# A change to a kernel

A Trainium2 kernel in raw Bass. Each change is traced through the code before it is run; then its result is given, and at the end why.

## The inputs

From the reference program:

~~~python
kernel_name = 'mk_gnn_preln_d2_gnn_r32_623a99'
~~~

The reference program's inputs, by name, type and shape:

~~~text
x: float32 [3125, 64]
src: int32 [103125]
dst: int32 [103125]
edge_attr_64: float32 [103125, 64]
edge_weight: float32 [103125]
L0_gnn_We1: float32 [192, 64]
L0_gnn_be1: float32 [64]
L0_gnn_We2: float32 [64, 64]
L0_gnn_be2: float32 [64]
L0_gnn_We3: float32 [64, 64]
L0_gnn_be3: float32 [64]
L0_gnn_Wn1: float32 [128, 64]
L0_gnn_bn1: float32 [64]
L0_gnn_Wn2: float32 [64, 64]
L0_gnn_bn2: float32 [64]
L0_gnn_Wn3: float32 [64, 64]
L0_gnn_bn3: float32 [64]
L1_gnn_var_u: float32 [64, 8]
L1_gnn_var_c: float32 [8]
L1_gnn_var_w: float32 [8, 64, 64]
L1_gnn_var_b: float32 [64]
~~~

## The kernel

This version passes the check below. Parts that the changes do not touch are left out, as marked.

~~~python
from contextlib import ExitStack
import concourse.bass as bass
from concourse import mybir
F32 = mybir.dt.float32
I32 = mybir.dt.int32
BF16 = mybir.dt.bfloat16
ALU = mybir.AluOpType
ACT = mybir.ActivationFunctionType
AX_X = mybir.AxisListType.X
N = 3125
E = 103125
D = 64
M = 8
P = 125
NB = N // P
NT = E // P
TG = 3
NG = NT // TG
GE = TG * P
PAIRS = NG // 2
TRASH = N
ROWS = N + P
IC = 75
NIC = NT // IC
DC = D + 1
ZC = M * D
RB = 4
TURNS = NG // RB
WG = 64
WT = 16
CB = 4
NCH = -(-NB // CB)
CW = CB * P
EPS = 1e-5
ROUND = 1.5 * 2.0 ** 23
PARTS = 3
TW = 256
def chunk_blocks(c):
    return range(c * CB, min(NB, c * CB + CB))
def chunk_cols(c):
    return c * CW, min(N, c * CW + CW)
def build_gnn(nc, a, out):
    tA = nc.dram_tensor("table_src", (N, D), F32, kind="Internal").ap()
    tB = nc.dram_tensor("table_dst", (N, D), F32, kind="Internal").ap()
    tU = nc.dram_tensor("table_logit_src", (N, M), F32, kind="Internal").ap()
    tV = nc.dram_tensor("table_logit_dst", (N, M), F32, kind="Internal").ap()
    tZ = nc.dram_tensor("table_value_dst", (N * M, D), F32, kind="Internal").ap()
    tLo = nc.dram_tensor("sources_mod_p", (E,), BF16, kind="Internal").ap()
    tZrow = tZ.rearrange("(n m) f -> n (m f)", m=M)
    sum0 = [nc.dram_tensor(f"sum0_{q}", (ROWS, DC), F32, kind="Internal").ap() for q in range(TG)]
    sum1 = [nc.dram_tensor(f"sum1_{q}", (ROWS, D), F32, kind="Internal").ap() for q in range(TG)]
    with ExitStack() as ctx:
        def sb(name, shape, dt=F32):
            return ctx.enter_context(nc.sbuf_tensor(name, shape, dt))
        def sem(name):
            return ctx.enter_context(nc.semaphore(name))
        pair = [ctx.enter_context(nc.psum_tensor(f"banks{k}", [128, 1024], F32)) for k in range(4)]
        bank = [pair[k // 2][:, k % 2 * 512:(k % 2 + 1) * 512] for k in range(8)]
# ... lines 59 to 110 left out
        X = sb("X", [128, RB, TG, 2 * D])
        Y = sb("Y", [P, 2, TG, D])
        XT = sb("XT", [128, RB, GE])
        H1 = sb("H1", [DC, RB, GE])
        H2 = sb("H2", [P, RB, TG, DC])
        KB = sb("KB", [P, RB, GE], I32)
        S = sb("S", [P, RB, TG, P])
        SL = sb("SL", [P, 2, TG, P])
        dd = sb("dd", [P, 4, TG])
        C = sb("C", [P, 2, TG, DC])
        C1 = sb("C1", [P, RB, TG, D])
        slot_s = sb("slot_s", [P, RB, TG], I32)
        slot_d = sb("slot_d", [P, 2, TG], I32)
        slot_c = sb("slot_c", [P, RB, TG], I32)
        U = sb("U", [P, RB, TG, M])
        V = sb("V", [P, 2, TG, M])
        Z = sb("Z", [P, 2, TG, ZC])
        zero = Z[:].rearrange("p j q f -> p (j q f)")[:, 0:(NB + 1) * DC].rearrange("p (b f) -> p b f", f=DC)
        KBT = sb("KBT", [WG, RB, GE], I32)
        OT = sb("OT", [WG, RB, GE])
        BW = sb("BW", [WG, RB, D])
        VW = sb("VW", [WG, RB, M])
        L = sb("L", [P, RB, TG, M])
        EX = sb("EX", [P, RB, TG, M])
# ... lines 135 to 137 left out
        LOB = abf[:, 0:RB * GE // 2].bitcast(BF16).rearrange("p (j e) -> p j e", j=RB)
        TM = abf[:, RB * GE // 2:RB * GE // 2 + TG * NB * M].rearrange("p (q h m) -> p q h m", q=TG, m=M)
# ... lines 140 to 147 left out
        OLT = H2[:].rearrange("p j q f -> p (j q f)")[:, 0:RB * GE // 2].bitcast(BF16).rearrange(
            "p (j e) -> p j e", j=RB)
        HM = r8[:]
        flat = Z[:].rearrange("p j q f -> p (j q f)")
        at_oe, at_oh, at_end = RB * TG * WT * M, RB * TG * (WT * M + WG), RB * TG * (WT * M + WG + WT)
        Q = flat[:, 0:at_oe].rearrange("p (j q n m) -> p j q n m", j=RB, q=TG, m=M)
        OE = flat[:, at_oe:at_oh].rearrange("p (j q n) -> p j q n", j=RB, q=TG)
        OH = flat[:, at_oh:at_end].rearrange("p (j q n) -> p j q n", j=RB, q=TG)
        ZW = X[:, :, :, 0:D]
        R = XT
# ... lines 158 to 192 left out
        lo_load = [sem(f"lo_load{j}") for j in range(RB)]
        u_HM, u_log, u_max, u_sum, u_rec, u_scale, u_head, u_OH = (
            sem(f"u_{n}") for n in ("HM", "log", "max", "sum", "rec", "scale", "head", "OH"))
        u_OLT, u_cand, u_TM, u_sel = sem("u_OLT"), sem("u_cand"), sem("u_TM"), sem("u_sel")
        u_OT, u_V, u_S, u_L, u_EX, u_Q, u_R, u_RS, u_C, u_CS = (
            sem(f"u_{n}") for n in ("OT", "V", "S", "L", "EX", "Q", "R", "RS", "C", "CS"))
        slots_ready = [sem(f"slots_ready{l}") for l in range(2)]
# ... lines 200 to 210 left out
            def __init__(self):
                self.n, self.at = 0, {}
            def add(self, *names):
                for name in names:
                    self.n += 1
                    self.at[name] = self.n
        dv, ac, pe_ = Steps(), Steps(), Steps()
        dv.add("rawf", "hi1", "hi2", "hi3", "lo", "ones0", "ones2", "onesH1", "onesH2", "neg_u", "pads", "padd", "w_ex")
        for k in range(6):
            dv.add(("turned", k), ("turned_f", k))
        dv.add("sh1", "sh2", "sh3")
        dv.add("mean", "xc", "sq", "var", "rstd", "norm", "relu")
        for c in range(NCH):
            dv.add(("ab", c))
        for c in range(NCH):
            dv.add(("agg", c))
        for c in range(NCH):
            dv.add(("x1", c))
        dv.add("mean'", "xc'", "sq'", "var'", "rstd'", "norm'", "relu'")
        for b in range(NB):
            dv.add(("z", b), ("u", b))
        dv.add("u1", "r1", "u2", "r2", "u3", "y01", "y012", "yx", "y")
        ac.add("std")
        for c in range(NCH):
            ac.add(("hT", c))
        for c in range(NCH):
            ac.add(("g1", c))
        for c in range(NCH):
            ac.add(("g2", c))
        ac.add("std'")
        for c in range(NCH):
            ac.add(("h'T", c))
        for k in range(6):
            pe_.add(("turn", k))
        for c in range(NCH):
            pe_.add(("hT", c))
        for c in range(NCH):
            pe_.add(("ab", c))
        for s in ("agg", "g1", "g2", "x1"):
            for c in range(NCH):
                pe_.add((s, c))
        for c in range(NCH):
            pe_.add(("h'T", c))
        for b in range(NB):
            pe_.add(("z", b))
        def done_dve(eng, name):
            eng.wait_ge(dve_step, dv.at[name])
        def done_act(eng, name):
            eng.wait_ge(act_step, ac.at[name])
        def done_pe(eng, name):
            eng.wait_ge(pe_step, pe_.at[name])
        DEPTH = 4
        def over_groups(eng, body):
            for s in range(2 * RB):
                body(s // RB, s % RB)
            with eng.Fori(2, TURNS) as t:
                for j in range(RB):
                    body(t, j)
            for s in range(TURNS * RB, NG + DEPTH):
                body(s // RB, s % RB)
        def back(step, t, j, k):
            jk = (j - k) % RB
            tk = t + (j - k - jk) // RB
            if not isinstance(t, int) or 0 <= RB * tk + jk < NG:
                step(tk, jk)
        def done(eng, counter, t, j, k=0):
            g = RB * t + j - k
            if not isinstance(t, int) or g >= 0:
                eng.wait_ge(counter, g + 1)
        def load_flag(eng):
            eng.wait_ge(flag_ready, 1)
            return eng.value_load(flag_i[0:1, 0:1], min_val=0, max_val=1)
        edge_in = a["edge_attr_64"]
        nodes = "(b p) f -> p b f"
        VAT = 256
        WIN_SPAN = 20
        WL = 19
        block = ctx.enter_context(nc.Block())
        @block.sync
        def _(sp):
            sp.dma_start(rawi[:, 0], a["src"].rearrange("(c q p) -> q c p", q=IC, p=P)).then_inc(idx_in, 16)
            sp.dma_start(rawi[:, 1], a["dst"].rearrange("(c q p) -> q c p", q=IC, p=P)).then_inc(idx_in, 16)
            sp.dma_start(raw[:, 2], a["edge_weight"].rearrange("(c q p) -> q c p", q=IC, p=P)).then_inc(idx_in, 16)
            sp.dma_start(x[:], a["x"].rearrange(nodes, p=P)).then_inc(x_in, 16)
            We1 = a["L0_gnn_We1"]
            loads = [
                (w_ex[0:D, :], We1[0:D, :]),
                (w_ab[0:D, 0:D], We1[D:2 * D, :]),
                (w_ab[0:D, D:2 * D], We1[2 * D:3 * D, :]),
                (w_ab[D:DC, 0:D], a["L0_gnn_be1"].unsqueeze(0)),
                (w2[0:D, :], a["L0_gnn_We2"]), (w2[D:DC, :], a["L0_gnn_be2"].unsqueeze(0)),
                (w3[0:D, :], a["L0_gnn_We3"]), (w3[D:DC, :], a["L0_gnn_be3"].unsqueeze(0)),
                (wn1h[0:D, :], a["L0_gnn_Wn1"][0:D, :]), (wn1h[D:DC, :], a["L0_gnn_bn1"].unsqueeze(0)),
                (wn1a[:], a["L0_gnn_Wn1"][D:2 * D, :]),
                (wn2[0:D, :], a["L0_gnn_Wn2"]), (wn2[D:DC, :], a["L0_gnn_bn2"].unsqueeze(0)),
                (wn3[0:D, :], a["L0_gnn_Wn3"]), (wn3[D:DC, :], a["L0_gnn_bn3"].unsqueeze(0)),
                (w_z[:], a["L1_gnn_var_w"].rearrange("m c d -> c m d")),
                (w_u[0:D, M:2 * M], a["L1_gnn_var_u"]), (w_u[D:DC, M:2 * M], a["L1_gnn_var_c"].unsqueeze(0)),
                (vb[:], a["L1_gnn_var_b"].partition_broadcast(P)),
            ]
            sp.wait_ge(pool_memset, 1)
            for dst, src in loads:
                sp.dma_start(dst, src).then_inc(weights_in, 16)
            for q in range(TG):
                sp.dma_start(sum0[q].rearrange(nodes, p=P), zero).then_inc(zero_out, 16)
                sp.dma_start(sum1[q].rearrange(nodes, p=P), zero[:, :, 0:D]).then_inc(zero_out, 16)
            done_dve(sp, "lo")
            sp.dma_start(tLo.rearrange("(c q p) -> q c p", q=IC, p=P), lo_bf).then_inc(lo_out, 16)
            done_dve(sp, ("ab", NCH - 1))
            sp.dma_start(tA.rearrange(nodes, p=P), ab[:, :, 0:D]).then_inc(table_out, 16)
            sp.dma_start(tB.rearrange(nodes, p=P), ab[:, :, D:2 * D]).then_inc(table_out, 16)
            flag_ = load_flag(sp)
            with sp.If(flag_):
                def rows0w(t, j):
                    g = RB * t + j
                    done(sp, f_T, t, j, RB)
                    sp.dma_start(X[0:P, j, :, 0:D], edge_in[bass.ds(g * GE, GE), :].rearrange("(q p) f -> p q f", p=P)
                                 ).then_inc(x_load[j], 16)
                    done(sp, f_OT, t, j, RB)
                    sp.sem_inc(sp_go, 1)
                    sp.dma_start(KBT[:, j, :], a["dst"][bass.ds(g * GE, GE)].partition_broadcast(WG)
                                 ).then_inc(kbt_load[0][j], 16)
                    done(sp, f_h1, t, j, RB)
# ... lines 334 to 339 left out
                def rows0(i, j):
                    g = 2 * i + j
                    sp.wait_ge(pe_g[0], g * PE0 + P0_T)
                    sp.wait_ge(dve_g[0], g * DVE0 + D0_S)
                    sp.dma_start(X[0:P, j, :, 0:D], edge_in[bass.ds(g * GE, GE), :].rearrange("(q p) f -> p q f", p=P)
                                 ).then_inc(rows_in[0][j], 16)
                    sp.dma_start(KB[:, j, :], a["dst"][bass.ds(g * GE, GE)].partition_broadcast(P)
                                 ).then_inc(rows_in[0][j], 16)
# ... lines 348 to 362 left out
                def rows1w(t, j):
                    g = RB * t + j
                    done(sp, u_V, t, j, RB)
                    sp.sem_inc(sp_go, 1)
                    first = sp.value_load(base_gi[0:1, bass.ds(g, 1)], min_val=0, max_val=N - WG)
                    sp.dma_start(VW[:, j, :], tV[bass.ds(first, WG), :]).then_inc(bw_load[j], 16)
                    done(sp, u_C, t, j, RB)
                    sp.sem_inc(sp_go, 1)
                    for q in range(TG):
                        first = sp.value_load(base_ti[0:1, bass.ds(g * TG + q, 1)], min_val=0, max_val=N - WT)
                        sp.dma_start(ZW[:, j, q, :], tZ[bass.ds(first * M, WT * M), :]).then_inc(zw_load[j], 16)
# ... lines 374 to 378 left out
                def rows1(i, j):
                    g = 2 * i + j
                    sp.wait_ge(dve_g[1], g * DVE1 + D1_S)
                    sp.dma_start(KB[:, j, :], a["src"][bass.ds(g * GE, GE)].partition_broadcast(P)
                                 ).then_inc(rows_in[1][j], 16)
                with sp.Fori(0, PAIRS) as i:
                    rows1(i, 0)
                    rows1(i, 1)
                rows1(PAIRS, 0)
            for q in range(TG):
                sp.wait_ge(scat[1][q], 16 * NG)
            for q in range(TG):
                sp.dma_start(sm[:, q, :, 0:D], sum1[q][0:N, :].rearrange(nodes, p=P)).then_inc(sums1_in, 16)
            done_dve(sp, "y")
            sp.dma_start(out.rearrange(nodes, p=P), h[:]).then_inc(y_out, 16)
            sp.wait_ge(y_out, 16)
        @block.gpsimd
        def _(pool):
            pool.memset(w_ab[:], 0.0)
            pool.memset(w_u[:], 0.0)
            pool.memset(zero, 0.0).then_inc(pool_memset, 1)
            pool.memset(ident[:], 0.0).then_inc(const_ready, 1)
            pool.wait_ge(const_ready, 1)
            pool.affine_select(out=ident[:], in_=ident[:], compare_op=ALU.not_equal, fill=1.0, base=0,
                               pattern=[[-1, 128]], channel_multiplier=1).then_inc(const_ready, 1)
            pool.wait_ge(const_ready, 2)
            pool.memset(tri[:], 1.0).then_inc(const_ready, 1)
            pool.wait_ge(const_ready, 3)
            pool.affine_select(out=tri[:], in_=tri[:], compare_op=ALU.is_gt, fill=0.0, base=0,
                               pattern=[[-1, P]], channel_multiplier=1).then_inc(const_ready, 1)
            pool.iota(trash[:], [[0, 1]], base=TRASH, channel_multiplier=1,
                      allow_small_or_imprecise_dtypes=True).then_inc(const_ready, 1)
            pool.iota(part[:], [[0, 1]], base=0, channel_multiplier=1,
                      allow_small_or_imprecise_dtypes=True).then_inc(const_ready, 1)
            pool.iota(iota_g[:], [[1, WG]], base=0, channel_multiplier=0,
                      allow_small_or_imprecise_dtypes=True).then_inc(const_ready, 1)
            def gathers0w(t, j):
                done(pool, slots_ready[0], t, j)
                pool.sem_inc(pool_go, 1)
                for q in range(TG):
                    pool.indirect_dma_start(X[0:P, j, q, D:2 * D], None, tA,
                                            bass.IndirectOffsetOnAxis(ap=slot_s[:, j, q:q + 1], axis=0)
                                            ).then_inc(gat_a[0][j][q], 16)
            def scatters1w(t, j):
                done(pool, u_CS, t, j)
                for q in range(TG):
                    pool.wait_ge(scat[1][q], 16 * (RB * t + j))
                    pool.sem_inc(retired[1], 1)
                    pool.indirect_dma_start(sum1[q], bass.IndirectOffsetOnAxis(ap=slot_c[:, j, q:q + 1], axis=0),
                                            C1[:, j, q, :], None, compute_op=ALU.add).then_inc(scat[1][q], 16)
            def body1w(t, j):
                back(scatters1w, t, j, 4)
            def gathers(l, i, j):
                g = 2 * i + j
                pool.wait_ge(slots_ready[l], g + 1)
                pool.sem_inc(pool_go, 1)
                for q in range(TG):
                    to_a = X[0:P, j, q, D:2 * D] if l == 0 else U[:, j, q, :]
                    to_b = Y[:, j, q, :] if l == 0 else Z[:, j, q, :]
                    pool.indirect_dma_start(to_a, None, tA if l == 0 else tU,
                                            bass.IndirectOffsetOnAxis(ap=slot_s[:, j, q:q + 1], axis=0)
                                            ).then_inc(gat_a[l][j][q], 16)
                    pool.indirect_dma_start(to_b, None, tB if l == 0 else tZrow,
                                            bass.IndirectOffsetOnAxis(ap=slot_d[:, j, q:q + 1], axis=0)
                                            ).then_inc(gat_b[l][j][q], 16)
                    if l == 1:
                        pool.indirect_dma_start(V[:, j, q, :], None, tV,
                                                bass.IndirectOffsetOnAxis(ap=slot_d[:, j, q:q + 1], axis=0)
                                                ).then_inc(gat_v[j][q], 16)
            def scatters(l, i, j):
                g = 2 * i + j
                for q in range(TG):
                    pool.wait_ge(scat[l][q], 16 * g)
                    pool.sem_inc(retired[l], 1)
                pool.wait_ge(dve_g[l], g * (DVE0, DVE1)[l] + (D0_C, D1_C)[l] + 2 * (DVE0, DVE1)[l])
                pool.sem_inc(pool_go, 1)
                for q in range(TG):
                    pool.indirect_dma_start((sum0, sum1)[l][q],
                                            bass.IndirectOffsetOnAxis(ap=slot_c[:, j, q:q + 1], axis=0),
                                            (C, C1)[l][:, j, q, :], None, compute_op=ALU.add
                                            ).then_inc(scat[l][q], 16)
            for l in range(2):
                if l == 0:
                    pool.wait_ge(table_out, 32)
                    pool.wait_ge(zero_out, 16 * 2 * TG)
                else:
                    pool.wait_ge(table_out, 64)
                    pool.wait_ge(z_out[0], 16 * (NB - NB // 2))
                    pool.wait_ge(z_out[1], 16 * (NB // 2))
                flag_ = load_flag(pool)
                with pool.If(flag_):
                    if l == 0:
                        over_groups(pool, lambda t, j: back(gathers0w, t, j, 0))
                    else:
                        over_groups(pool, body1w)
                with pool.Else():
                    gathers(l, 0, 0)
                    with pool.Fori(0, PAIRS) as i:
                        gathers(l, i, 1)
                        scatters(l, i, 0)
# ... lines 479 to 482 left out
        def _(act):
            def norm_std(name, var):
                done_dve(act, var)
                act.activation(st[:, 2], st[:, 1], ACT.Sqrt, bias=eps_col[:, 0:1], scale=1.0 / D).then_inc(act_step, 1)
            def slots(l, i, j):
                g = 2 * i + j
                act.copy(slot_s[:, j, :], src_i[:, bass.ds(g * TG, TG)])
                act.copy(slot_d[:, j, :], dst_i[:, bass.ds(g * TG, TG)]).then_inc(slots_ready[l], 1)
            norm_std("std", "var")
            for c in range(NCH):
                lo, hi = chunk_cols(c)
                done_pe(act, ("hT", c))
                act.copy(hT[0:D, lo:hi], bank[c % 2][0:D, 0:hi - lo]).then_inc(act_step, 1)
            def group0(i, j):
                g = 2 * i + j
                act.wait_ge(pe_g[0], (g + 2) * PE0 + P0_T)
                act.copy(XT[:, j, :], bank[j % 2][:, 0:GE]).then_inc(act_g[0], 1)
                slots(0, i + 1, j)
                act.wait_ge(pe_g[0], (g + 2) * PE0 + P0_H1)
                act.activation(H1[0:D, j, :], bank[2 + j % 2][0:D, 0:GE], ACT.Relu).then_inc(act_g[0], 1)
                act.wait_ge(pe_g[0], (g + 2) * PE0 + P0_H2)
                act.activation(H2[:, j, :, 0:D], bank[4 + j % 2][0:P, 0:TG * D].rearrange("p (q f) -> p q f", q=TG),
                               ACT.Relu).then_inc(act_g[0], 1)
# ... lines 506 to 509 left out
            def slots_w(l, t, j):
                act.copy(slot_s[:, j, :], src_i[:, bass.ds((RB * t + j) * TG, TG)]).then_inc(slots_ready[l], 1)
            def turned_w(t, j):
                done(act, f_T, t, j)
                done(act, f_h1, t, j, RB)
                act.copy(XT[:, j, :], bank[j % 2][:, 0:GE]).then_inc(f_XT, 1)
                slots_w(0, t + 1, j)
            def hidden1_w(t, j):
                done(act, f_h1, t, j)
                done(act, f_h2, t, j, RB)
                act.activation(H1[0:D, j, :], bank[2 + j % 2][0:D, 0:GE], ACT.Relu).then_inc(f_H1, 1)
            def hidden2_w(t, j):
                done(act, f_h2, t, j)
                done(act, f_seg, t, j, RB)
                act.activation(H2[:, j, :, 0:D], bank[4 + j % 2][0:P, 0:TG * D].rearrange("p (q f) -> p q f", q=TG),
                               ACT.Relu).then_inc(f_H2, 1)
            def sources0_w(t, j):
                done(act, f_SL, t, j, RB)
                act.dma_start(KB[:, j, :], a["src"][bass.ds((RB * t + j) * GE, GE)].partition_broadcast(P)
                              ).then_inc(kb_load[0][j], 16)
            def body0w(t, j):
                back(sources0_w, t, j, -2)
                back(turned_w, t, j, 0)
                back(hidden1_w, t, j, 1)
                back(hidden2_w, t, j, 2)
            flag_ = load_flag(act)
            with act.If(flag_):
                for j in range(RB):
                    slots_w(0, 0, j)
                sources0_w(0, 0)
                sources0_w(0, 1)
                over_groups(act, body0w)
            with act.Else():
                slots(0, 0, 0)
                slots(0, 0, 1)
                with act.Fori(0, PAIRS) as i:
                    group0(i, 0)
                    group0(i, 1)
                group0(PAIRS, 0)
                for c in range(NCH):
                    lo, hi = chunk_cols(c)
                    act.wait_ge(sum_pe, c + 1)
                    act.copy(sT[:, lo:hi], bank[c % 2][0:DC, 0:hi - lo]).then_inc(sum_act, 1)
                act.wait_ge(sum_act, NCH)
                act.sem_inc(sT_ready, 1)
            for s, to in (("g1", hT), ("g2", nT2)):
                for c in range(NCH):
                    lo, hi = chunk_cols(c)
                    done_pe(act, (s, c))
                    act.activation(to[0:D, lo:hi], bank[c % 2][0:D, 0:hi - lo], ACT.Relu).then_inc(act_step, 1)
            norm_std("std'", "var'")
            for c in range(NCH):
                lo, hi = chunk_cols(c)
                done_pe(act, ("h'T", c))
                act.copy(hT[0:D, lo:hi], bank[c % 2][0:D, 0:hi - lo]).then_inc(act_step, 1)
            def group1(i, j):
                g = 2 * i + j
                act.wait_ge(dve_g[1], (g + 2) * DVE1 + D1_SUB)
                act.activation(EX[:, j], L[:, j], ACT.Exp).then_inc(act_g[1], 1)
                act.wait_ge(pe_g[1], (g + 2) * PE1 + P1_C)
                slots(1, i + 1, j)
            def exps_w(t, j):
                done(act, u_L, t, j)
                done(act, u_Q, t, j, RB)
                act.activation(EX[:, j], L[:, j], ACT.Exp).then_inc(u_EX, 1)
            def reduced_w(t, j):
                done(act, u_R, t, j)
                done(act, u_C, t, j, RB)
                act.copy(R[:, j, :], bank[2 + j % 2][:, 0:GE]).then_inc(u_RS, 1)
            def combined_w(t, j):
                g = RB * t + j
                done(act, u_C, t, j)
                act.wait_ge(retired[1], TG * g)
                act.copy(slot_c[:, j, :], slot_all[:, bass.ds(g * TG, TG)])
                act.copy(C1[:, j], bank[4 + j % 2][0:P, 0:TG * D].rearrange("p (q f) -> p q f", q=TG)).then_inc(u_CS, 1)
            def rows1_w(t, j):
                at = bass.ds((RB * t + j) * GE, GE)
                done(act, u_OT, t, j, RB)
                act.dma_start(KBT[:, j, :], a["dst"][at].partition_broadcast(WG)).then_inc(kbt_load[1][j], 16)
                done(act, u_S, t, j, RB)
                act.dma_start(KB[:, j, :], a["src"][at].partition_broadcast(P)).then_inc(kb_load[1][j], 16)
                done(act, u_OLT, t, j, RB)
                act.dma_start(LOB[:, j, :], tLo[at].partition_broadcast(P)).then_inc(lo_load[j], 16)
            def body1w(t, j):
                back(rows1_w, t, j, -2)
                back(reduced_w, t, j, 2)
                back(combined_w, t, j, 3)
                back(exps_w, t, j, 1)
            flag_ = load_flag(act)
            with act.If(flag_):
                act.wait_ge(f_dd, 1)
                act.wait_ge(lo_out, 16)
                done_dve(act, "u3")
                rows1_w(0, 0)
                rows1_w(0, 1)
                over_groups(act, body1w)
            with act.Else():
                slots(1, 0, 0)
                slots(1, 0, 1)
                with act.Fori(0, PAIRS) as i:
                    group1(i, 0)
                    group1(i, 1)
                group1(PAIRS, 0)
        @block.vector
        def _(dve):
            def step(ins):
                ins.then_inc(dve_step, 1)
            windows = [0]
            def win(ins):
                windows[0] += 1
                ins.then_inc(win_dve, 1)
                dve.wait_ge(win_dve, windows[0])
            def layer_norm(t):
                step(dve.tensor_reduce(st[:, 0], x[:], AX_X, ALU.add))
                done_dve(dve, "mean" + t)
                step(dve.scalar_tensor_tensor(out=h[:], in0=st[:, 0].unsqueeze(2).to_broadcast([P, NB, D]),
                                              scalar=-1.0 / D, in1=x[:], op0=ALU.mult, op1=ALU.add))
                done_dve(dve, "xc" + t)
                step(dve.tensor_tensor(sq, h[:], h[:], ALU.mult))
                done_dve(dve, "sq" + t)
                step(dve.tensor_reduce(st[:, 1], sq, AX_X, ALU.add))
                done_act(dve, "std" + t)
                step(dve.reciprocal(st[:, 3], st[:, 2]))
                done_dve(dve, "rstd" + t)
                step(dve.tensor_tensor(h[:], h[:], st[:, 3].unsqueeze(2).to_broadcast([P, NB, D]), ALU.mult))
                done_dve(dve, "norm" + t)
                step(dve.tensor_scalar(h[:], h[:], 0.0, None, ALU.max))
            dve.memset(eps_col[:], EPS)
            win(dve.memset(ones[:], 1.0))
            win(dve.memset(sT[:], 0.0))
            dve.wait_ge(idx_in, 48)
            step(dve.tensor_copy(raw[:, 0:2], rawi))
            def blocks_of(to, from_, names):
                step(dve.tensor_scalar(to, from_, 1.0 / P, -(P - 1) / 2.0 / P, ALU.mult, ALU.add))
                done_dve(dve, names[0])
                step(dve.tensor_scalar(to, to, ROUND, None, ALU.add))
                done_dve(dve, names[1])
                step(dve.tensor_scalar(to, to, -ROUND, None, ALU.add))
                done_dve(dve, names[2])
# ... lines 649 to 733 left out
            def group0(i, j):
                g = 2 * i + j
                base = (g + 2) * DVE0
                equal_rows(0, i, j, dst_f)
                for q in range(TG):
                    dve.wait_ge(gat_a[0][j][q], (i + 1) * 16)
                    dve.wait_ge(gat_b[0][j][q], (i + 1) * 16)
                dve.tensor_tensor(X[0:P, j, :, D:2 * D], X[0:P, j, :, D:2 * D], Y[:, j], ALU.add).then_inc(dve_g[0], 1)
                dve.wait_ge(pe_g[0], (g + 2) * PE0 + P0_C)
                dve.tensor_copy(C[:, j], bank[6 + j % 2][0:P, 0:TG * DC].rearrange("p (q f) -> p q f", q=TG)
                                ).then_inc(dve_g[0], 1)
            def window_t(t, j):
                dve.wait_ge(kbt_load[0][j], (t + 1) * 16)
                done(dve, f_h1, t, j, RB)
                dve.tensor_scalar(OT[:, j, :], KBT[:, j, :], base_p[0:WG, bass.ds(RB * t + j, 1)], None,
                                  ALU.is_equal).then_inc(f_OT, 1)
            def window_e(t, j):
                done(dve, f_seg, t, j, RB)
                dve.tensor_tensor(OE[:, j], iota_g[:].unsqueeze(1).to_broadcast([P, TG, WG]),
                                  rel_g[:, bass.ds((RB * t + j) * TG, TG)].unsqueeze(2).to_broadcast([P, TG, WG]),
                                  ALU.is_equal).then_inc(f_OE, 1)
            def add_window(t, j):
                done(dve, f_seg, t, j)
                done(dve, f_acc, t, j, 1)
                first = dve.value_load(base_gi[0:1, bass.ds(RB * t + j, 1)], min_val=0, max_val=N - WG)
                to = sT[:, bass.ds(first, WG)]
                dve.tensor_tensor(to, to, bank[6 + j % 2][0:DC, 0:WG], ALU.add).then_inc(f_acc, 1)
            def same_before(t, j):
                g = RB * t + j
                dve.wait_ge(kb_load[0][j], (t + 1) * 16)
                done(dve, f_cnt, t, j, 2)
                for q in range(TG):
                    last = dve.scalar_tensor_tensor(out=SL[:, j % 2, q, :], in0=KB[:, j, q * P:(q + 1) * P],
                                                    scalar=src_f[:, bass.ds(g * TG + q, 1)], in1=tri[:],
                                                    op0=ALU.is_equal, op1=ALU.mult)
                last.then_inc(f_SL, 1)
            def count_before(t, j):
                g = RB * t + j
                done(dve, f_SL, t, j)
                dve.tensor_reduce(counts[:, bass.ds(g * TG, TG)], SL[:, j % 2], AX_X, ALU.add).then_inc(f_cnt, 1)
            def body0w(t, j):
                back(window_t, t, j, 0)
                back(same_before, t, j, 1)
                back(window_e, t, j, 2)
                back(count_before, t, j, 1)
                back(add_window, t, j, 3)
# ... lines 780 to 818 left out
            def group1(i, j):
# ... lines 820 to 846 left out
                dve.wait_ge(pe_g[1], (g + 2) * PE1 + P1_C)
                dve.tensor_copy(C1[:, j], bank[6 + j % 2][0:P, 0:TG * D].rearrange("p (q f) -> p q f", q=TG)
                                ).then_inc(s, 1)
            done_dve(dve, ("u", NB - 1))
            of_u = urow[:].rearrange("p b m -> p (b m)")
            step(dve.tensor_copy(u_parts[:, 0, :], of_u))
            done_dve(dve, "u1")
            step(dve.tensor_tensor(u_rest, of_u, u_parts[:, 0, :], ALU.subtract))
            done_dve(dve, "r1")
            step(dve.tensor_copy(u_parts[:, 1, :], u_rest))
            done_dve(dve, "u2")
            step(dve.tensor_tensor(u_rest, u_rest, u_parts[:, 1, :], ALU.subtract))
            done_dve(dve, "r2")
            step(dve.tensor_copy(u_parts[:, 2, :], u_rest))
            def window1_t(t, j):
                dve.wait_ge(kbt_load[1][j], (t + 1) * 16)
                done(dve, u_V, t, j, RB)
                dve.tensor_scalar(OT[:, j, :], KBT[:, j, :], base_p[0:WG, bass.ds(RB * t + j, 1)], None,
                                  ALU.is_equal).then_inc(u_OT, 1)
            def sources_t(t, j):
                dve.wait_ge(lo_load[j], (t + 1) * 16)
                done(dve, u_cand, t, j, RB)
                dve.tensor_scalar(OLT[:, j, :], LOB[:, j, :], part[:, 0:1], None, ALU.is_equal).then_inc(u_OLT, 1)
            def block_mask(t, j):
                done(dve, u_TM, t, j, 1)
                dve.tensor_tensor(HM, iota_g[:, 0:NB].unsqueeze(1).to_broadcast([P, TG, NB]),
                                  src_hi[:, bass.ds((RB * t + j) * TG, TG)].unsqueeze(2).to_broadcast([P, TG, NB]),
                                  ALU.is_equal).then_inc(u_HM, 1)
            def choose(t, j):
                done(dve, u_HM, t, j)
                done(dve, u_cand, t, j)
                done(dve, u_sel, t, j, 1)
                cand = pair[3 * (j % 2)][0:P, 0:TG * TW].rearrange("p (q n) -> p q n", q=TG)[:, :, 0:NB * M]
                dve.tensor_tensor(TM, cand.rearrange("p q (h m) -> p q h m", m=M),
                                  HM.unsqueeze(3).to_broadcast([P, TG, NB, M]), ALU.mult).then_inc(u_TM, 1)
            def source_logits(t, j):
                done(dve, u_TM, t, j)
                dve.tensor_reduce(U[:, j], TM.rearrange("p q h m -> p q m h"), AX_X, ALU.add).then_inc(u_sel, 1)
            def same_source(t, j):
                kf = src_f[:, bass.ds((RB * t + j) * TG, TG)]
                dve.wait_ge(kb_load[1][j], (t + 1) * 16)
                done(dve, u_R, t, j, RB)
                dve.tensor_tensor(S[:, j], KB[:, j, :].rearrange("p (q f) -> p q f", q=TG),
                                  kf.unsqueeze(2).to_broadcast([P, TG, P]), ALU.is_equal).then_inc(u_S, 1)
            def logits(t, j):
                done(dve, u_sel, t, j)
                done(dve, u_V, t, j)
                done(dve, u_EX, t, j, RB)
                dve.tensor_tensor(L[:, j], U[:, j], bank[4 + j % 2][0:P, VAT:VAT + TG * M].rearrange(
                    "p (q m) -> p q m", q=TG), ALU.add).then_inc(u_log, 1)
            def logits_max(t, j):
                done(dve, u_log, t, j)
                dve.tensor_reduce(r4[:, 0], L[:, j], AX_X, ALU.max).then_inc(u_max, 1)
            def logits_less_max(t, j):
                done(dve, u_max, t, j)
                dve.tensor_tensor(L[:, j], L[:, j], r4[:, 0].unsqueeze(2).to_broadcast([P, TG, M]),
                                  ALU.subtract).then_inc(u_L, 1)
            def exp_sums(t, j):
                done(dve, u_EX, t, j)
                dve.tensor_reduce(r4[:, 1], EX[:, j], AX_X, ALU.add).then_inc(u_sum, 1)
            def edge_weights(t, j):
                done(dve, u_sum, t, j)
                dve.reciprocal(r4[:, 2], r4[:, 1]).then_inc(u_rec, 1)
            def edge_scales(t, j):
                done(dve, u_rec, t, j)
                dve.tensor_tensor(r4[:, 3], r4[:, 2], wgt[:, bass.ds((RB * t + j) * TG, TG)],
                                  ALU.mult).then_inc(u_scale, 1)
            def head_weights(t, j):
                done(dve, u_scale, t, j)
                dve.tensor_tensor(EX[:, j], EX[:, j], r4[:, 3].unsqueeze(2).to_broadcast([P, TG, M]),
                                  ALU.mult).then_inc(u_head, 1)
            def tile_window(t, j):
                done(dve, u_Q, t, j, RB)
                dve.tensor_tensor(OH[:, j], iota_g[:, 0:WT].unsqueeze(1).to_broadcast([P, TG, WT]),
                                  rel_t[:, bass.ds((RB * t + j) * TG, TG)].unsqueeze(2).to_broadcast([P, TG, WT]),
                                  ALU.is_equal).then_inc(u_OH, 1)
            def window_weights(t, j):
                done(dve, u_head, t, j)
                done(dve, u_OH, t, j)
                done(dve, u_R, t, j, RB)
                dve.tensor_tensor(Q[:, j], OH[:, j].unsqueeze(3).to_broadcast([P, TG, WT, M]),
                                  EX[:, j].unsqueeze(2).to_broadcast([P, TG, WT, M]), ALU.mult).then_inc(u_Q, 1)
            def body1w(t, j):
                back(exp_sums, t, j, 2)
                back(block_mask, t, j, 1)
                back(edge_weights, t, j, 2)
                back(choose, t, j, 1)
                back(edge_scales, t, j, 2)
                back(source_logits, t, j, 1)
                back(head_weights, t, j, 2)
                back(tile_window, t, j, 2)
                back(logits, t, j, 1)
                back(window_weights, t, j, 2)
                back(logits_max, t, j, 1)
                back(same_source, t, j, 1)
                back(logits_less_max, t, j, 1)
                back(window1_t, t, j, 0)
                back(sources_t, t, j, 0)
            flag_ = load_flag(dve)
            with dve.If(flag_):
                over_groups(dve, body1w)
            with dve.Else():
                with dve.Fori(0, PAIRS) as i:
                    group1(i, 0)
                    group1(i, 1)
                group1(PAIRS, 0)
            dve.wait_ge(sums1_in, 16 * TG)
            step(dve.tensor_tensor(h[:], sm[:, 0, :, 0:D], sm[:, 1, :, 0:D], ALU.add))
            done_dve(dve, "y01")
            step(dve.tensor_tensor(h[:], h[:], sm[:, 2, :, 0:D], ALU.add))
            done_dve(dve, "y012")
            step(dve.tensor_tensor(h[:], h[:], vb[:].unsqueeze(1).to_broadcast([P, NB, D]), ALU.add))
            done_dve(dve, "yx")
            step(dve.tensor_tensor(h[:], h[:], x[:], ALU.add))
        @block.tensor
        def _(pe):
            def turn_nodes(name, from_, width, act_name):
                for c in range(NCH):
                    if c >= 2:
                        done_act(pe, (act_name, c - 2))
                    for n, b in enumerate(chunk_blocks(c)):
                        last = pe.transpose(bank[c % 2][0:width, n * P:(n + 1) * P], from_(b), ident[0:P, 0:P])
                    last.then_inc(pe_step, 1)
            pe.wait_ge(const_ready, 2)
            done_dve(pe, "rawf")
            for k in range(6):
                what, half = k // 2, k % 2
                for n, c in enumerate(range(0, 6) if half == 0 else range(6, NIC)):
                    last = pe.transpose(bank[2 + k][0:P, n * IC:(n + 1) * IC], raw[:, what, c, :], ident[0:IC, 0:IC])
                last.then_inc(pe_step, 1)
            done_dve(pe, ("turned_f", 5))
            pe.wait_ge(win_dve, 1)
            for k in range(2):
                lo, hi = (0, 6 * IC) if k == 0 else (6 * IC, NT)
                pe.matmul(bank[2 + k][0:P, 0:hi - lo], ones[:], dst_f[0:1, lo:hi], start=True, stop=True
                          ).then_inc(win_pe, 1)
            pe.wait_ge(win_dve, WIN_SPAN)
            pe.transpose(bank[4][0:1, 0:P], span[:, 0:1], ident[0:P, 0:P]).then_inc(win_pe, 1)
            done_dve(pe, "relu")
            turn_nodes("hT", lambda b: h[:, b, :], D, "hT")
            done_act(pe, ("hT", NCH - 1))
# ... lines 988 to 1016 left out
            def turn_w(t, j):
                pe.wait_ge(x_load[j], (t + 1) * 16)
                for q in range(TG):
                    pe.wait_ge(gat_a[0][j][q], (t + 1) * 16)
                done(pe, f_XT, t, j, 2)
                for q in range(TG):
                    last = pe.transpose(bank[j % 2][:, q * P:(q + 1) * P], X[0:P, j, q, :], ident[0:P, 0:P])
                last.then_inc(f_T, 1)
            def layer1_w(t, j):
                done(pe, f_OT, t, j)
                pe.wait_ge(bw_load[j], (t + 1) * 16)
                done(pe, f_XT, t, j)
                done(pe, f_H1, t, j, 2)
                pe.matmul(bank[2 + j % 2][0:D, 0:GE], w_ex[:], XT[:, j, :], start=True, stop=False)
                pe.matmul(bank[2 + j % 2][0:D, 0:GE], BW[:, j, :], OT[:, j, :], start=False, stop=True
                          ).then_inc(f_h1, 1)
            def layer2_w(t, j):
                done(pe, f_H1, t, j)
                done(pe, f_H2, t, j, 2)
                for q in range(TG):
                    last = pe.matmul(bank[4 + j % 2][0:P, q * D:(q + 1) * D], H1[:, j, q * P:(q + 1) * P], w2[:],
                                     start=True, stop=True)
                last.then_inc(f_h2, 1)
            def segment_w(t, j):
                done(pe, f_H2, t, j)
                done(pe, f_OE, t, j)
                done(pe, f_acc, t, j, 2)
                for q in range(TG):
                    last = pe.matmul(bank[6 + j % 2][0:DC, 0:WG], H2[:, j, q, :], OE[:, j, q, :],
                                     start=(q == 0), stop=(q == TG - 1))
                last.then_inc(f_seg, 1)
            def body0w(t, j):
                back(turn_w, t, j, 0)
                back(layer1_w, t, j, 1)
                back(layer2_w, t, j, 2)
                back(segment_w, t, j, 3)
# ... lines 1053 to 1071 left out
                    done_dve(pe, ("agg", c - 2))
                pe.matmul(bank[2 + c % 2][0:D, 0:hi - lo], w3[:], sT[:, lo:hi], start=True, stop=True
                          ).then_inc(pe_step, 1)
            done_dve(pe, ("agg", NCH - 1))
            for c in range(NCH):
                lo, hi = chunk_cols(c)
                if c >= 2:
                    done_act(pe, ("g1", c - 2))
                pe.matmul(bank[c % 2][0:D, 0:hi - lo], wn1h[:], hT[:, lo:hi], start=True, stop=False)
                pe.matmul(bank[c % 2][0:D, 0:hi - lo], wn1a[:], nT2[0:D, lo:hi], start=False, stop=True
                          ).then_inc(pe_step, 1)
            done_act(pe, ("g1", NCH - 1))
            for c in range(NCH):
                lo, hi = chunk_cols(c)
                if c >= 2:
                    done_act(pe, ("g2", c - 2))
                pe.matmul(bank[c % 2][0:D, 0:hi - lo], wn2[:], hT[:, lo:hi], start=True, stop=True
                          ).then_inc(pe_step, 1)
            done_act(pe, ("g2", NCH - 1))
            for c in range(NCH):
                if c >= 2:
                    done_dve(pe, ("x1", c - 2))
                for n, b in enumerate(chunk_blocks(c)):
                    last = pe.matmul(bank[4 + c % 2][0:P, n * D:(n + 1) * D], nT2[:, b * P:(b + 1) * P], wn3[:],
                                     start=True, stop=True)
                last.then_inc(pe_step, 1)
            done_dve(pe, "relu'")
            turn_nodes("h'T", lambda b: h[:, b, :], D, "h'T")
            done_act(pe, ("h'T", NCH - 1))
            for b in range(NB):
                if b >= 2:
                    done_dve(pe, ("u", b - 2))
                pe.matmul(bank[2 * (b % 2)][0:P, :], hT[0:D, b * P:(b + 1) * P],
                          w_z[:].rearrange("c m d -> c (m d)"), start=True, stop=True)
                pe.matmul(bank[2 * (b % 2) + 1][0:P, 0:2 * M], hT[:, b * P:(b + 1) * P], w_u[:],
                          start=True, stop=True).then_inc(pe_step, 1)
            done_dve(pe, ("u", NB - 1))
            def group1(i, j):
                g = 2 * i + j
                pe.wait_ge(dve_g[1], (g + 2) * DVE1 + D1_Z)
                for q in range(TG):
                    for m in range(M):
                        last = pe.matmul(bank[6 + j % 2][0:P, q * D:(q + 1) * D], S[:, j, q, :],
                                         Z[:, j, q, m * D:(m + 1) * D], start=(m == 0), stop=(m == M - 1))
                last.then_inc(pe_g[1], 1)
            def logits_w(t, j):
                done(pe, u_OT, t, j)
                pe.wait_ge(bw_load[j], (NG - j + RB - 1) // RB * 16 + (t + 1) * 16)
                done(pe, u_log, t, j, 2)
                for q in range(TG):
                    last = pe.matmul(bank[4 + j % 2][0:P, VAT + q * M:VAT + (q + 1) * M],
                                     OT[:, j, q * P:(q + 1) * P], VW[:, j, :], start=True, stop=True)
                last.then_inc(u_V, 1)
            def candidates_w(t, j):
                done(pe, u_OLT, t, j)
                done(pe, u_TM, t, j, 2)
                for q in range(TG):
                    for k in range(PARTS):
                        last = pe.matmul(pair[3 * (j % 2)][0:P, q * TW:q * TW + NB * M],
                                         OLT[:, j, q * P:(q + 1) * P], u_parts[:, k, :],
                                         start=(k == 0), stop=(k == PARTS - 1))
                last.then_inc(u_cand, 1)
            def reduce_w(t, j):
                done(pe, u_Q, t, j)
                done(pe, u_S, t, j)
                done(pe, u_RS, t, j, 2)
                for q in range(TG):
                    last = pe.matmul(bank[2 + j % 2][:, q * P:(q + 1) * P], Q[:, j, q].rearrange("p n m -> p (n m)"),
                                     S[:, j, q, :], start=True, stop=True)
                last.then_inc(u_R, 1)
            def combine_w(t, j):
                done(pe, u_RS, t, j)
                pe.wait_ge(zw_load[j], (t + 1) * 16 * TG)
                done(pe, u_CS, t, j, 2)
                for q in range(TG):
                    last = pe.matmul(bank[4 + j % 2][0:P, q * D:(q + 1) * D], R[:, j, q * P:(q + 1) * P],
                                     ZW[:, j, q, :], start=True, stop=True)
                last.then_inc(u_C, 1)
            def body1w(t, j):
                back(reduce_w, t, j, 2)
                back(combine_w, t, j, 3)
                back(candidates_w, t, j, 0)
                back(logits_w, t, j, 0)
            flag_ = load_flag(pe)
            with pe.If(flag_):
                done_dve(pe, "u3")
                over_groups(pe, body1w)
            with pe.Else():
                with pe.Fori(0, PAIRS) as i:
                    group1(i, 0)
                    group1(i, 1)
                group1(PAIRS, 0)
NAMES = ["x", "src", "dst", "edge_attr_64", "edge_weight", "L0_gnn_We1", "L0_gnn_be1", "L0_gnn_We2", "L0_gnn_be2",
         "L0_gnn_We3", "L0_gnn_be3", "L0_gnn_Wn1", "L0_gnn_bn1", "L0_gnn_Wn2", "L0_gnn_bn2", "L0_gnn_Wn3",
         "L0_gnn_bn3", "L1_gnn_var_u", "L1_gnn_var_c", "L1_gnn_var_w", "L1_gnn_var_b"]
def kernel(**inputs):
    import numpy as _np
    import concourse.bacc as _bacc
    from concourse import mybir as _mybir
    from concourse.bass_utils import run_bass_kernel_spmd as _run
    nc = _bacc.Bacc("TRN2", target_bir_lowering=False, num_devices=1)
    arrays, aps = {}, {}
    for name in NAMES:
        v = _np.ascontiguousarray(inputs[name])
        arrays[f"in_{name}"] = v
        aps[name] = nc.dram_tensor(f"in_{name}", v.shape, _mybir.dt.from_np(v.dtype), kind="ExternalInput").ap()
    out = nc.dram_tensor("out_0", (N, D), _mybir.dt.float32, kind="ExternalOutput").ap()
    build_gnn(nc, aps, out)
    r = _run(nc, [arrays], core_ids=[0])
    return r.results[0]["out_0"]
~~~

## The check

Each version is built for the chip and then run in the instruction-level simulator with its race detector on. The run must end, and the outputs must be finite and agree with the reference within bounds. A version can fail by a data race, a semaphore race, a deadlock, NaN or inf, wrong values, a read of memory that it has not written, or a refusal by the build. The simulator fills memory that was never written with NaN and refuses most reads of bytes that still belong to an earlier tile.

## Change 1, to the kernel above

~~~diff
--- before.py
+++ after.py
@@ -259,7 +259,7 @@
             eng.wait_ge(act_step, ac.at[name])
         def done_pe(eng, name):
             eng.wait_ge(pe_step, pe_.at[name])
-        DEPTH = 4
+        DEPTH = 6
         def over_groups(eng, body):
             for s in range(2 * RB):
                 body(s // RB, s % RB)
@@ -427,7 +427,7 @@
                     pool.indirect_dma_start(sum1[q], bass.IndirectOffsetOnAxis(ap=slot_c[:, j, q:q + 1], axis=0),
                                             C1[:, j, q, :], None, compute_op=ALU.add).then_inc(scat[1][q], 16)
             def body1w(t, j):
-                back(scatters1w, t, j, 4)
+                back(scatters1w, t, j, 5)
             def gathers(l, i, j):
                 g = 2 * i + j
                 pool.wait_ge(slots_ready[l], g + 1)
@@ -592,8 +592,8 @@
                 act.dma_start(LOB[:, j, :], tLo[at].partition_broadcast(P)).then_inc(lo_load[j], 16)
             def body1w(t, j):
                 back(rows1_w, t, j, -2)
-                back(reduced_w, t, j, 2)
-                back(combined_w, t, j, 3)
+                back(reduced_w, t, j, 4)
+                back(combined_w, t, j, 5)
                 back(exps_w, t, j, 1)
             flag_ = load_flag(act)
             with act.If(flag_):
@@ -927,16 +927,16 @@
                 dve.tensor_tensor(Q[:, j], OH[:, j].unsqueeze(3).to_broadcast([P, TG, WT, M]),
                                   EX[:, j].unsqueeze(2).to_broadcast([P, TG, WT, M]), ALU.mult).then_inc(u_Q, 1)
             def body1w(t, j):
-                back(exp_sums, t, j, 2)
+                back(exp_sums, t, j, 3)
                 back(block_mask, t, j, 1)
-                back(edge_weights, t, j, 2)
+                back(edge_weights, t, j, 3)
                 back(choose, t, j, 1)
-                back(edge_scales, t, j, 2)
+                back(edge_scales, t, j, 3)
                 back(source_logits, t, j, 1)
-                back(head_weights, t, j, 2)
-                back(tile_window, t, j, 2)
+                back(head_weights, t, j, 3)
+                back(tile_window, t, j, 3)
                 back(logits, t, j, 1)
-                back(window_weights, t, j, 2)
+                back(window_weights, t, j, 3)
                 back(logits_max, t, j, 1)
                 back(same_source, t, j, 1)
                 back(logits_less_max, t, j, 1)
@@ -1148,8 +1148,8 @@
                                      ZW[:, j, q, :], start=True, stop=True)
                 last.then_inc(u_C, 1)
             def body1w(t, j):
-                back(reduce_w, t, j, 2)
-                back(combine_w, t, j, 3)
+                back(reduce_w, t, j, 4)
+                back(combine_w, t, j, 5)
                 back(candidates_w, t, j, 0)
                 back(logits_w, t, j, 0)
             flag_ = load_flag(pe)
~~~

### Trace

1. Hunks in order.
- `DEPTH = 4` to 6: tail of `over_groups`, both layers, all engines.
- Pool `scatters1w` 4 to 5: `C1`, `slot_c`, `scat[1]`, `retired[1]`.
- ACT `reduced_w` 2 to 4, `combined_w` 3 to 5: `R`, banks 2/3, `C1`, banks 4/5, `u_RS`, `u_CS`.
- DVE: the chain from `exp_sums` to `window_weights` goes 2 to 3: `EX`, `r4`, `OH`, `Q`.
- PE `reduce_w` 2 to 4, `combine_w` 3 to 5: banks 2/3 and 4/5, `u_R`, `u_C`.

2. Does the tail drain? NT = 825, NG = 275, TURNS = 68. The static tail covers s = 272 to 280. The longest delay, 5, needs s = 279, so group 274 is reached. Trip 280 is filtered by `0 <= RB * tk + jk < NG`. In layer 0 the extra trips are filtered the same way.

3. Do the loop trips address valid groups? At t=2, j=0 with k=5: jk=3 and tk = 2 + (0-5-3)//4 = 0, so group 3. `combine_w` then waits `u_CS` for 3-2+1 = 2 and `zw_load[3]` for 48. With k=4 it is group 4, and `done(act, u_C, t, j, RB)` waits for 1. No wait value is negative. At t=67, j=3 the lookahead of `rows1_w` reaches group 273, below 275.

4. Can the longer lag starve the rings of four? SP `rows1w(g)` loads `VW`, then blocks on `done(sp, u_C, t, j, RB)`, that is combine(g-4), which PE now issues in trip g+1. The `VW` load of g+1 comes behind that wait. PE trip g+1 runs reduce(g-3), combine(g-4), candidates(g+1), logits(g+1), so the combine precedes the `logits_w` that needs the `VW`. It is tight but not circular on the printed lines. SP's own order in lines 374 to 378 is left out.

5. DVE against PE: in trip s, `same_source(s-1)` waits `u_R` of s-5, issued at PE trip s-1, whose reduce needs `u_Q` of s-5 from DVE trip s-2. `window_weights(s-3)` waits `u_R` of s-7, PE trip s-3. Neither closes a cycle.

6. Are the SBUF rings safe? `Q` and `S` wait `u_R` four back, `R` and `ZW` wait `u_C` four back, and `EX` is rewritten only after `u_Q` four back. `exps_w(s-1)` needs `u_Q(s-5)`, from DVE trip s-2. `r4[:, 1]` to `r4[:, 3]` are used within one DVE trip, with each result waited on by its semaphore. `C1` and `slot_c` remain under `retired[1]`, `TG * g`. These hold.

7. PSUM banks 2/3: reduce(g) waits `u_RS` of g-2, and ACT copies after `u_R`. Candidates use `pair[3 * (j % 2)]`, banks 0,1 or 6,7. Neither pair meets the moved code.

8. Banks 4/5 are shared by two streams. `logits_w` writes `bank[4 + j % 2]` at columns 256 to 279, and DVE `logits` reads them. `combine_w` writes columns 0 to 191 of the same bank, and ACT `combined_w` reads them. In PE trip s, combine(s-5) uses the bank of parity s-1. DVE trip s reads logits(s-1) from that same bank. What orders these two?

9. In the earlier version, reduce(s-2) preceded combine(s-3) in PE trip s and waited `u_Q(s-2)`. `window_weights(s-2)` stood behind `back(logits, t, j, 1)` in DVE trip s, so reaching that `u_Q` meant the read of logits(s-1) was over. The combine was therefore ordered after the read, without a wait naming `u_log`.

10. After the change, reduce(s-4) in PE trip s waits `u_Q(s-4)`. With delay 3 that increment belongs to DVE trip s-1, where the logits finished are those of s-2. The other waits before combine(s-5) are `u_S(s-4)` (DVE trip s-3), `u_RS(s-6)`, `u_RS(s-5)`, `zw_load` of s-5 (SP, after `u_C(s-9)`) and `u_CS(s-7)`. PE's preceding `logits_w(s-1)` waits `u_log` only of s-3. None follows logits(s-1).

11. With numbers, s = 5: PE `logits_w(4)` fills bank 4 columns 256 to 279 in trip 4. In trip 5 PE runs reduce(1) on `u_Q` >= 2, then combine(0) into bank 4 columns 0 to 191. DVE logits(4) reads bank 4 in its trip 5, after `choose(4)` and `source_logits(4)`. `u_Q` = 2 came from `window_weights(1)` in DVE trip 4. So the matmul write and the Vector read of bank 4 are unordered. A middle trip, s = 100, repeats it with combine(95) and logits(99) on bank 5. At the end, s = 275: combine(270) and logits(274), bank 4.

12. Do disjoint columns excuse it? Both touch partitions 0 to 124. The Trainium skill's PSUM page says two engines in one bank and quadrant at once collide even at disjoint columns, and asks for a semaphore guard by bank and quadrant, not by address.

13. The ACT side: combined(s-5) reads the bank of parity s-1, and `logits_w(s+1)` writes that bank in PE trip s+1. Formerly reduce(s-1) in that trip needed `u_EX(s-1)`, issued by ACT after combined(s-3). Now reduce(s-3) needs `u_EX(s-3)`, from ACT trip s-2, while combined(s-5) stands in ACT trip s. The `combine_w(s-4)` between waits `u_RS(s-4)`, which ACT issues before combined(s-5), and `u_CS(s-6)`. The `u_OT(s+1)` wait reaches DVE trip s+1, whose `exp_sums(s-2)` only covers `u_EX` of ACT trip s-1. A second unordered pair remains. ACT's combined(s-5) and DVE's logits(s-1) reading one bank is a third.

14. Timing: combine(s-5) has its inputs early and may often end before the slower DVE reaches logits(s-1). That is chance, not order. Values would probably still be right, since columns are disjoint and each group is closed by its own `start=True, stop=True`.

15. Weighing: no deadlock appears on the printed lines, and the SBUF rings and tail hold. The lost order on banks 4/5 first arises at trip 5, combine(0) against logits(4). It exists on every schedule as a missing edge, though actual overlap depends on timing. If the windowed branch runs, the forecast is a data race through a PSUM bank conflict.

Verdict before the run: it fails with a data race (chance of passing: 17 in 100).

### Result

The version failed with a data race.

~~~text
PsumBankConflict: PSUM bank conflict (core 0): DVE READ(banks2) and the earlier PE WRITE(banks2) both use PSUM bank 4, partitions 0-31, and nothing orders them: the earlier instruction is PE instruction #3308 and engine DVE is only synchronized with PE instructions through #3302.
Prior Instruction I-6270 :  PE Matmult out=[dt.float32@banks2_set+128:[[1024, 125], [1, 64]]] in=[dt.float32@X_set+256:[[1536, 128], [1, 64]], dt.float32@XT_set+250:[[1500, 128], [1, 125]]] start_tensor_calc=True stop_tensor_calc=True tile_size=(128, 128) tile_position=(0, 0)  update:S[u_C]++1
Current Instruction I-4572 : DVE TensorTensor wait:S[u_EX]>=1 out=[dt.float32@L_set:[[96, 125], [1, 24]]] in=[dt.float32@U_set:[[96, 125], [1, 24]], dt.float32@banks2_set+256:[[1024, 125], [1, 24]]] op=AluOpType.add  update:S[u_log]++1
~~~

## Trying a fix

Steps 10 and 11 found this: combine(0), PE #3308 updating `u_C`, and DVE logits(4), waiting `u_EX` >= 1, meet in bank 4. PE needs `u_log` of s-1 before combine(s-5), and, for step 13's pair, `u_CS` of g-6 before `logits_w(g)`. Ordering all users by bank also closes read against read.

~~~diff
--- before.py
+++ after.py
@@ -1118,4 +1118,5 @@
                 done(pe, u_OT, t, j)
                 pe.wait_ge(bw_load[j], (NG - j + RB - 1) // RB * 16 + (t + 1) * 16)
+                done(pe, u_CS, t, j, 6)
                 done(pe, u_log, t, j, 2)
                 for q in range(TG):
@@ -1148,6 +1149,9 @@
                                      ZW[:, j, q, :], start=True, stop=True)
                 last.then_inc(u_C, 1)
+            def logits_read(t, j):
+                done(pe, u_log, t, j)
             def body1w(t, j):
                 back(reduce_w, t, j, 4)
+                back(logits_read, t, j, 1)
                 back(combine_w, t, j, 5)
                 back(candidates_w, t, j, 0)
~~~

Each bank now goes logits write, DVE read, combine, ACT copy, next logits write. `back` drops the wait for group 275, so the tail cannot ask for a 276th `u_log`. logits(s-1) needs only PE work through trip s-1, and combined(g-6) only PE work through trip g-1, so no cycle appears. A deadlock through left-out lines or a hidden second race remains possible, but looks unlikely. Chance of passing: 88 in 100.

The patched version passed the check.

The run confirms that the two waits together pass and end; they were not run on a chip. They cure the fault on printed lines, one per side of the combine, and keep all new delays. The hunk waiting on `u_CS` was not tested alone; it covers step 13's pair, which no message reported. Given up is the freedom of combine(s-5), and of the PE work behind it, to run ahead of logits(s-1).

## Why change 1 failed

The deciding rule is the Trainium skill's PSUM page: two engines in one bank and quadrant at once collide even at disjoint columns, with an error and wrong or dropped data. Before the change, reduce's wait on `u_Q` protected these lines, because `window_weights` stood behind `logits` in the same DVE trip. A chip is harmed if the two accesses overlap in time; this was not run.

The trace in hindsight. Steps 8 to 11 decided it and hold. On recount the tail runs trips 272 to 280, `u_Q` = 2 comes from DVE trip 4, and the bank is 5 at s = 100 and 4 at s = 275.

The message settles that the windowed branch runs, which step 15 left conditional. Step 13's two extra pairs follow from the printed waits, but the message does not report them; the patched version orders both. Step 4 left a doubt about left-out lines; the patched version keeps the same delays and ends, so no deadlock lies there.

Step 14's timing remark, that the combine may often finish early, was a guess. Its remark that values would probably still be right because the columns are disjoint does not hold on a chip where the accesses overlap: by the PSUM page such a read can return wrong data at disjoint columns too.

To carry over. When a software pipeline's delays are changed, list every pair of stages on different engines that share a PSUM bank in the same 32-partition quadrant, disjoint columns included, and recompute which semaphore wait orders each pair under the new delays. An order that came only through another stage's wait can vanish without any wait being edited.
